# A change to a kernel

A Trainium2 kernel in raw Bass. Each change is traced through the code before it is run; then its result is given, and at the end why.

## The kernel

This version passes the check below. Parts that the changes do not touch are left out, as marked.

~~~python
from contextlib import ExitStack
import concourse.bass as bass
from concourse import mybir
F32, F16, I32, F32R = mybir.dt.float32, mybir.dt.float16, mybir.dt.int32, mybir.dt.float32r
I16, U8 = mybir.dt.int16, mybir.dt.uint8
ACT = mybir.ActivationFunctionType
ALU = mybir.AluOpType
AX = mybir.AxisListType
P = 128
N, C, IC, HID, NEXP, NE = 6250, 256, 512, 1024, 8, 100000
EPS = 1e-5
NT = -(-N // P)
NP_ = NT * P
LAST = N - (NT - 1) * P
KC, KI, KH = C // P, IC // P, HID // P
# ... lines 16 to 19 left out
PACK = 3
BASEONE, SHIFT = float(1 << 15), 8
ROUND = float(3 << 22)
ROLES = 3
SPAN = ((0, 2 * NT), (NT, 4 * NT), (3 * NT, 5 * NT))
KEYS = ROLES * WIN * NT // PACK
NWIN = -(-P // WIN)
GPB = -(-NWIN // ROLES)
# ... lines 28 to 33 left out
NG = NT - DENSE[0]
# ... lines 35 to 52 left out
EPAD = 896 * P
PHASE_ROWS = EPAD // P + 1
NROWS = PHASES * PHASE_ROWS
FAR = 8191
EW = 1024
EROWS = EPAD // EW
FULL = NE // EW // 32 * 32
assert N <= FAR and FULL + 1 == NE // EW and NE % EW
T1SCALE = 2048.0
# ... lines 62 to 69 left out
def gnn_ffn_kernel(nc, x, src, dst, w1t, g1, b1, w2t, g2, b2, fw1, fb1, fwg, fbg, fwd, fbd, out, upto=99):
    with ExitStack() as ctx:
        m = Names()
        m.sem = lambda name: ctx.enter_context(nc.semaphore(name))
# ... lines 74 to 86 left out
        def at(name, off, shape, dt):
            return nc.alloc_sbuf_tensor_at(name, shape, dt, offset=base + off)
        R1, R2, R3, R4, R5 = 0, 52224, 102400, 152576, 177664
        END = 229368 - base
        m.at = at
        m.r1, m.r2, m.r3, m.r4, m.r5 = R1, R2, R3, R4, R5
        m.x = at("x_sb", R2, [P, NT, C], F32)
        m.table1 = at("table1", R1, [P, NT, 2 * C], F16)
# ... lines 95 to 106 left out
        m.rows = at("rows", m.rows_at, [P, NT, RW], F32)
        m.w1 = at("fw1_parts", m.ff_at, [P, W1ITEMS, 2, 512], F16)
        m.end = END
        take = Place(m, R5)
        def small(name, shape, dt):
            return take(name, [P, *shape], dt)
        m.keyrem = small("keyrem", [3, WJ, WP], F32)
        m.tile_tab = m.at("tile_tab", take.next, [P, 2, 64], I32)
        m.gsrc = small("gsrc", [NG, TPG], I32)
        m.gloc = small("gloc", [NG, TPG], F32)
        m.id32 = small("id32", [P], F32)
        m.id16 = small("id16", [P], F16)
# ... lines 119 to 129 stand in the diff
        m.bn_b1 = small("bn_b1", [KI], F32)
        m.bn_g2 = small("bn_g2", [KC], F32)
        m.bn_b2 = small("bn_b2", [KC], F32)
        m.aff_a1 = small("aff_a1", [KI], F32)
# ... lines 134 to 153 left out
        m.ps = ctx.enter_context(nc.psum_tensor("ps", [P, 8, 512], F32))
        m.src_pad = nc.dram_tensor("src_pad", [EPAD], I32, kind="Internal").ap()
        m.dst_pad = nc.dram_tensor("dst_pad", [EPAD], I32, kind="Internal").ap()
        m.edge_rows = nc.dram_tensor("edge_rows", [NROWS, P], I32, kind="Internal").ap()
        m.xn_dram = nc.dram_tensor("xn_dram", [NP_, 2 * C], F16, kind="Internal").ap()
        m.w1_dram = nc.dram_tensor("w1_dram", [W1ITEMS, P, 2 * 512], F16, kind="Internal").ap()
        m.wd_dram = nc.dram_tensor("wd_dram", [WDITEMS, P, 2 * 512], F16, kind="Internal").ap()
# ... lines 161 to 164 left out
        m.s_chain, m.chained = m.sem("chain"), 0
        args = Names()
        args.x, args.src, args.dst, args.out = x, src, dst, out
# ... lines 168 to 171 left out
        lead = prepare(nc, m, args)
# ... lines 173 to 199 left out
def rsqrt(link, dve, y, v, t):
    link(dve.tensor_scalar(t.bitcast(I32), v.bitcast(I32), 1, None, ALU.arith_shift_right))
    link(dve.tensor_scalar(y.bitcast(I32), t.bitcast(I32), -1.0, float(0x5F3759DF), ALU.mult, ALU.add))
    for _ in range(3):
        link(dve.tensor_tensor(t, y, y, ALU.mult))
        link(dve.scalar_tensor_tensor(t, t, -0.5, v, ALU.mult, ALU.mult))
        last = dve.scalar_tensor_tensor(y, t, 1.5, y, ALU.add, ALU.mult)
        link(last)
def bytes_of(words):
    return words.bitcast(U8).rearrange("p j (n k) -> p j n k", k=4)
def halves_of(words):
# ... lines 211 to 218 stand in the diff
    EARLY = 3
    MOST = max(t1 - t0 for t0, t1 in SEARCH) * P
# ... lines 221 to 236 stand in the diff
    lrow, lsrc, lloc = take("lrow", [P, NR, P], I32), take("lsrc", [P, NR, P], F32), take("lloc", [P, NR, P], F32)
    pick, st, mv = take("pick", [NG, NR * P], F32), take("ln_st", [P, NT, 6], F32), take("ln_mv", [P, NT, 2], F32)
    assert take.next <= m.r3 + 37632 + GR * BT * 4 * C
    take = Place(m, m.r1 + 31232)
# ... lines 241 to 243 left out
    in_group, odd, oddf = take("in_group", [P, WJ, 2], F16), take("odd", [WP, 1], I32), take("oddf", [WP, 1], F32)
    assert take.next <= m.r2
    take = Place(m, m.work)
    nodes, nodeh = take("nodes", [P, NT], F32), take("nodeh", [P, NT], F32)
# ... lines 248 to 255 stand in the diff
    wf, wrow = take("win_f", [WP, WJ], F32), take("win_row", [WP, WJ], I32)
    row0, wn, over = take("row0", [WP, WJ], F32), take("win_n", [WP, WJ], F32), take("over", [WP, 2], F32)
    w5 = take("w5", [WP, WJ], F32)
    bi, b8, b128, bphase = (take(n, [NG, 1], I32) for n in ("b_i", "b_i8", "b_i128", "b_phase"))
# ... lines 260 to 270 stand in the diff
    s_edges, s_lrow = m.sem("a_edges"), m.sem("a_lrow")
    s_xa, s_xb, s_xtail, s_shift, s_xn, s_par = (S("a_" + n) for n in ("xa", "xb", "xtail", "shift", "xn", "par"))
    s_first, s_firstm, s_deg, s_wa, s_bs, s_rowi = (S("a_" + n) for n in ("first", "firstm", "deg", "wa", "bs", "rowi"))
    s_bc, s_col, s_idx, s_lidx, s_lsp, s_lT, s_gl = (S("a_" + n) for n in ("bc", "col", "idx", "lidx", "lsp", "lT", "gl"))
    s_over, s_overs, s_gcol, s_levels = S("a_over"), S("a_overs"), S("a_gcol"), S("a_levels")
    s_scale, s_hi, s_lo, s_out, s_gsrc = S("a_scale"), S("a_hi"), S("a_lo"), S("a_out"), S("a_gsrc")
# ... lines 277 to 326 stand in the diff
            for t in range(t0, t1):
                act.wait_ge(s_near, n + 1)
                if n >= SIGNS:
                    act.wait_ge(s_seen, n - SIGNS + 1)
# ... lines 331 to 361 stand in the diff
        pool.iota(iota_s[:, :], [[1, MOST]], base=0, channel_multiplier=0, allow_small_or_imprecise_dtypes=True).then_inc(s_const, 1)
        pool.iota(nodes[:, :], [[P, NT]], base=0, channel_multiplier=1, allow_small_or_imprecise_dtypes=True).then_inc(s_const, 1)
        pool.iota(m.iota_r[:, :], [[1, P]], base=0, channel_multiplier=0, allow_small_or_imprecise_dtypes=True).then_inc(s_const, 1)
        pool.iota(m.iota_k[:, :], [[1, KEYS]], base=0, channel_multiplier=0, allow_small_or_imprecise_dtypes=True).then_inc(s_const, 1)
        pool.memset(tri[:, :], 1.0).then_inc(s_const, 1)
# ... lines 367 to 374 stand in the diff
        pool.memset(pick[:, :], 1.0).then_inc(s_const, 1)
# ... lines 376 to 405 left out
        for j in range(WJ):
            pool.indirect_dma_start(edges[:, j, :], None, m.edge_rows,
                                    bass.IndirectOffsetOnAxis(ap=wrow[:, j:j + 1], axis=0)).then_inc(s_edges, 16)
        pool.wait_ge(s_lidx, 1)
        for c in range(NR):
            pool.indirect_dma_start(lrow[:, c, :], None, m.edge_rows,
                                    bass.IndirectOffsetOnAxis(ap=lidx[:, c:c + 1], axis=0)).then_inc(s_lrow, 16)
        pool.wait_ge(s_gsrc, 1)
        pool.wait_ge(s_out, 16 * len(STORES))
    def tensor(pe):
        def search(q):
            t0, t1 = SEARCH[q]
            pe.wait_ge(s_above, q + 1)
            for t in range(t0, t1):
# ... lines 420 to 422 left out
                for k in range(NS):
                    rows = above[:, q % 2, k, (t - t0) * P:(t - t0 + 1) * P]
# ... lines 425 to 429 left out
        pe.wait_ge(s_oh, 3)
        for k in range(NS):
            last = pe.matmul(m.ps[:, 4, 0:NT], oh_l[:, k, :], oh_h[:, k, :], start=k == 0, stop=k == NS - 1)
# ... lines 433 to 439 stand in the diff
        search(2)
# ... lines 441 to 452 left out
        pe.matmul(m.ps[:, 6, 0:NT + 1], m.ones[0:1, :], first[0:1, :], start=True, stop=True).then_inc(s_bs, 1)
# ... lines 454 to 459 stand in the diff
        last.then_inc(s_idx, 1)
# ... lines 461 to 468 stand in the diff
        for b in range(2 * PACK):
# ... lines 470 to 476 left out
        pe.wait_ge(s_keys, 2 * PACK)
        for n in range(GPB):
# ... lines 479 to 483 left out
                last.then_inc(s_lT, 1)
# ... lines 485 to 492 stand in the diff
        dve.memset(m.agg.oh_k[96:P, :, :, NT:], BASEONE)
        dve.memset(m.agg.oh_k[96:P, :, 0, 0:NT], BASEONE)
        dve.memset(m.agg.oh_k[96:P, :, 1:, 0:NT], 0.0)
        dve.memset(ones16[:, :], 1.0)
        dve.memset(m.ones[:, :], 1.0)
# ... lines 498 to 517 stand in the diff
            dve.wait_ge(s_seen, until(q))
            link(dve.scalar_tensor_tensor(first[:, t], signed[:, t], 0.5, rowf[:, t], ALU.mult, ALU.add))
        link(dve.tensor_copy(flat_hi, delta[:, :]))
        dve.tensor_tensor(flat_lo, delta[:, :], flat_hi, ALU.subtract).then_inc(s_delta, 1)
        thresholds(0)
        dve.wait_ge(s_src, 48)
        link(dve.tensor_scalar(low_i[:, :], src_i[:, :], P - 1, None, ALU.bitwise_and))
        dve.scalar_tensor_tensor(half_words[:, :, 0], src_i[:, :], 2.0, low_i[:, :], ALU.mult, ALU.subtract).then_inc(s_words, 1)
        dve.tensor_scalar(head_i[:, 0, :], heads, P - 1, None, ALU.bitwise_and)
# ... lines 527 to 564 stand in the diff
        link(dve.tensor_scalar(w128[:, :], wi[:, :], 7, None, ALU.arith_shift_right))
# ... lines 566 to 568 left out
        link(dve.tensor_copy(row0[:, :], w8[:, :]))
# ... lines 570 to 590 stand in the diff
        dve.tensor_scalar(b8[:, :], bi[:, :], 3, None, ALU.arith_shift_right)
# ... lines 592 to 597 left out
        dve.tensor_scalar(over[:NG, 1:2], b8f[:, :], float(SLOTS), None, ALU.is_gt).then_inc(s_over, 1)
        dve.sem_inc(s_col, 1)
# ... lines 600 to 607 left out
        dve.tensor_copy(gcol[:, :], spread[:, :, 1]).then_inc(s_gcol, 1)
# ... lines 609 to 615 stand in the diff
            if i == KEYS_AT:
                dve.wait_ge(s_keys, 2)
                dve.tensor_scalar(valid[:, :, :], slot_c[:, :, :], -2.25, 2.25, ALU.max, ALU.min)
                link(dve.tensor_tensor(by_half(slot_s), by_half(slot_c), in_group[:, :, :].unsqueeze(2).to_broadcast([P, WJ, NADJ, 2]), ALU.add))
# ... lines 620 to 627 left out
                dve.sem_inc(s_keyed, 1)
            if i == LISTS:
# ... lines 630 to 633 left out
                dve.sem_inc(s_lsp, 1)
            if i == INDEX:
                dve.wait_ge(s_lT, 1)
# ... lines 637 to 655 stand in the diff
class Plan:
# ... lines 657 to 670 left out
    order, at, extra = [], [], list(range(NBUILT, NG))
# ... lines 672 to 695 left out
def aggregate_tensors(m):
    a = Names()
    take = Place(m, m.work)
# ... lines 699 to 701 left out
    take = Place(m, m.r5 + PARTR * 2048)
    a.idl = take("x_idl", [P, P], F16)
    a.src, a.dst = take("x_src", [P, XT], I32), take("x_dst", [P, XT], I32)
# ... lines 705 to 707 left out
    a.at, a.at_i, a.blk_i = take("x_at", [P, 1], F32), take("x_at_i", [1, 1], I32), take("x_blk_i", [1, 1], I32)
    a.cnt, a.cnt_i, a.end = take("x_cnt", [P, NT], F32), take("x_cnt_i", [P, NT], I32), take("x_end", [P, 2, NT], F32)
    a.first, a.sel, a.pick = take("x_first", [P, NT], F32), take("x_sel", [P, NT], F32), take("x_pick", [P, NT], F32)
    a.tmp = m.tmp_d
    assert take.next <= m.r5 + PACK * WJ * WP * 4
    take = Place(m, x_at)
    a.raw, a.parts, a.xshift = take("cv_raw", [P, RAWR, 512], F32), m.at("cv_parts", m.r5, [P, PARTR, 1024], F16), a.pick
    a.s_raw, a.s_put = [m.sem(f"cv_raw{q}") for q in range(RAWR)], [m.sem(f"cv_put{q}") for q in range(PARTR)]
    a.s_xs, a.s_cvhi, a.s_cvlo, a.s_zero = m.sem("cv_xs"), m.sem("cv_hi"), m.sem("cv_lo"), m.sem("cv_zero")
    a.s_abs, a.s_tail = m.sem("cv_abs"), m.sem("cv_tail")
    a.powers = ffn_powers(m)
    S = m.sem
    a.s_oh, a.s_build, a.s_adj = S("agg_oh"), S("agg_build"), S("agg_adj")
    a.s_dense, a.s_dhi, a.s_dev, a.s_dtp, a.s_dout = S("agg_dense"), S("agg_dhi"), S("agg_dev"), S("agg_dtp"), S("agg_dout")
    a.s_gat = [S(f"agg_gat{q}") for q in range(GR)]
    a.s_kept, a.s_back = [S(f"agg_kept{q}") for q in range(3)], [S(f"agg_back{q}") for q in range(3)]
# ... lines 724 to 730 left out
def convert(m, a, args):
# ... lines 732 to 742 left out
    def load(sp, n):
# ... lines 744 to 749 left out
        if what == "abs":
            k, q = divmod(i, NEXP // 2)
            from_, to = args.fwd[2 * q:2 * q + 2, k * P:(k + 1) * P, :].rearrange("e p c -> p e c"), raw(n).rearrange("p (e c) -> p e c", c=C)
        elif what == "x":
            if i < XITEMS - 1:
                from_, to = args.x[2 * i * P:2 * (i + 1) * P, :].rearrange("(t p) c -> p t c", p=P), raw(n).rearrange("p (t c) -> p t c", c=C)
            else:
                sp.wait_ge(a.s_zero, 2)
                from_, to = args.x[(NT - 1) * P:N, :], raw(n)[:LAST, 0:C]
        elif what == "w1":
            k, half = divmod(i, 2)
            from_, to = args.fw1[k * P:(k + 1) * P, half * 512:(half + 1) * 512], raw(n)
        else:
            e, k = divmod(i, KH // 2)
            from_, to = args.fwd[e, 2 * k * P:2 * (k + 1) * P, :].rearrange("(t p) c -> p t c", p=P), raw(n).rearrange("p (t c) -> p t c", c=C)
        sp.dma_start(to, from_).then_inc(a.s_raw[n % RAWR], 16)
    def store(sp, n):
# ... lines 767 to 770 left out
        if what == "x":
            k = min(2, NT - 2 * i)
            to = m.xn_dram[2 * i * P:(2 * i + k) * P, :].rearrange("(t p) c -> p t c", p=P)
            from_ = parts(n)[:, 0:512 * k].rearrange("p (t c) -> p t c", c=512)
        else:
            to, from_ = (m.w1_dram if what == "w1" else m.wd_dram)[i, :, :], parts(n)
        sp.dma_start(to, from_).then_inc(a.s_put[(n - NABS) % PARTR], 16)
    def high(act, n):
# ... lines 779 to 800 left out
        else:
            k = i % (KH // 2)
            for t in range(2):
                last = act.activation(parts(n)[:, t * C:(t + 1) * C], raw(n)[:, t * C:(t + 1) * C], ACT.Copy,
                                      scale=m.alpha[:, 2 * k + t:2 * k + t + 1])
            last.then_inc(a.s_cvhi, 1)
    def low(dve, n):
        what, i = kind(n)
        if what == "abs":
            return
        dve.wait_ge(a.s_cvhi, n - NABS + 1)
        if what == "x":
            k = min(2, NT - 2 * i)
            out = parts(n)[:, 0:512 * k].rearrange("p (t h c) -> p t h c", h=2, c=C)
            last = dve.tensor_tensor(out[:, :, 1, :], raw(n)[:, 0:C * k].rearrange("p (t c) -> p t c", c=C), out[:, :, 0, :], ALU.subtract)
        elif what == "w1":
            last = dve.scalar_tensor_tensor(parts(n)[:, 512:], raw(n), m.w1_scale[:, 0:1], parts(n)[:, 0:512], ALU.mult, ALU.subtract)
        else:
            k = i % (KH // 2)
            for t in range(2):
                last = dve.scalar_tensor_tensor(parts(n)[:, 512 + t * C:512 + (t + 1) * C], raw(n)[:, t * C:(t + 1) * C],
                                                m.alpha[:, 2 * k + t:2 * k + t + 1], parts(n)[:, t * C:(t + 1) * C], ALU.mult, ALU.subtract)
        if what == "x" and i == XITEMS - 1 - RAWR:
            last.then_inc(a.s_tail, 1)
            dve.wait_ge(a.s_tail, 1)
            last = dve.memset(raw(n)[:, 0:C], 0.0)
            last.then_inc(a.s_zero, 1)
            dve.wait_ge(a.s_zero, 2)
            dve.sem_inc(a.s_cvlo, 1)
        else:
            last.then_inc(a.s_cvlo, 1)
# ... lines 832 to 838 left out
    last = WIN * (w % ROLES) + window(w)[2] - 1
    return c0, min(c1, (last // PACK + 1) * NT)
def one_hots(dve, m, n):
    a = m.agg
    k, g = ORDER[n // GPB], n % GPB
    some = slice(0, P - 1)
    if n >= OHR:
        dve.wait_ge(a.s_build, n - OHR + 1)
    for i in windows_of(g):
        half, j, _ = window(i)
        w, (c0, c1) = 2 * (k - NBUILT) + half, span(i)
        dve.tensor_scalar(a.oh_r[some, n % OHR, i % ROLES, :], m.iota_r[some, :], m.keyrem[some, 1, j, w:w + 1], None, ALU.is_equal)
        last = dve.tensor_scalar(a.oh_k[some, n % OHR, i % ROLES, 0:c1 - c0], m.iota_k[some, c0:c1], m.keyrem[some, 0, j, w:w + 1],
                                 m.keyrem[some, 2, j, w:w + 1], ALU.is_equal, ALU.mult)
    last.then_inc(a.s_oh, 1)
# ... lines 854 to 860 left out
        rows, keys, (c0, c1) = a.oh_r[:, n % OHR, i % ROLES, :], a.oh_k[:, n % OHR, i % ROLES, :], span(i)
        if made > c0:
            pe.matmul(bank[:, c0:made], rows, keys[:, 0:made - c0], start=False, stop=True)
        last = pe.matmul(bank[:, made:c1], rows, keys[:, made - c0:c1 - c0], start=True, stop=i == windows_of(g)[-1])
        made = c1
    last.then_inc(a.s_build, 1)
def keep_built(act, m, n):
    a = m.agg
    q, g = divmod(n, GPB)
    if g == 0 and q >= 3:
        act.wait_ge(a.s_kept[q % 3], 16 * NPIECE * (q // 3))
    act.wait_ge(a.s_build, n + 1)
    counts = m.ps[:, n % 3, 0:KEYS].bitcast(U8).rearrange("r (g c k) -> r g k c", c=NT, k=4)
    d0 = ROLES * WIN * g
    whole, rest = divmod(min(ROLES * WIN, P - d0), PACK)
    to = lambda at, wide, k: m.adj[:, q % 3, d0 + at:d0 + at + wide * k, :].rearrange("r (g k) c -> r g k c", k=k)
    last = act.activation(to(0, whole, PACK), counts[:, 0:whole, 0:PACK, :], ACT.Copy)
    if rest:
        last = act.activation(to(PACK * whole, 1, rest), counts[:, whole:whole + 1, 0:rest, :], ACT.Copy)
    last.then_inc(a.s_adj, 1)
def self_loops(dve, m, q, piece):
    a = m.agg
    d0, d1, last = PIECES[piece]
# ... lines 884 to 894 left out
def aggregate(nc, m, args, second, table, agg, dis, lead=None):
# ... lines 896 to 914 left out
    def again(eng, before, each, after=None):
# ... lines 916 to 922 left out
    def stats(dve, b):
        n = P if b < NT - 1 else LAST
        for h in range(KC):
            last = dve.bn_stats(m.stats2[:, h, b, :], agg[:, h, b * P:b * P + n])
        last.then_inc(a.s_stats, 1)
# ... lines 928 to 982 left out
    def v_again(dve):
        def before():
            def link(ins):
                ins.then_inc(a.x_init, 1)
                before.n += 1
                dve.wait_ge(a.x_init, before.n)
# ... lines 989 to 1002 left out
            for k in range(6):
                of, to, by = a.end[:, k % 2, :], a.end[:, 1 - k % 2, :], 1 << k
# ... lines 1005 to 1011 left out
            def link(ins, n):
                ins.then_inc(a.x_chain, 1)
                dve.wait_ge(a.x_chain, it * CHAIN + n)
# ... lines 1015 to 1078 left out
    def t_main(pe):
        for i in range(nd + 1):
# ... lines 1081 to 1092 left out
            for c in range(NT):
# ... lines 1094 to 1100 left out
                if c == 30 and i in TURNS:
                    TURNS[i](pe)
# ... lines 1103 to 1109 stand in the diff
                        last.then_inc(a.s_quarter, 1)
            if i < nd:
                last.then_inc(a.s_dense, 1)
    def t_again(pe):
        def each(it):
            pe.wait_ge(a.x_at, it + 1)
            pe.sem_inc(a.x_seen, 1)
# ... lines 1117 to 1128 left out
    def a_dense_lo(act, i):
        b = p.dense[i]
        act.wait_ge(a.s_dense, blk0 + i + 1)
        act.activation(m.tmp_d[:, i % 2, :], m.ps[:, 3 + i % 2, C:2 * C], ACT.Copy, scale=dis[:, b:b + 1]).then_inc(a.s_dhi, 1)
    def a_gather_lo(act, g):
        act.wait_ge(a.s_gused, bat0 + PT * (g + 1))
        act.activation(m.tmp_g[:, g % 2, :], m.ps[:, 5 + g % 2, C:2 * C], ACT.Copy, scale=dis[:, g:g + 1]).then_inc(a.s_ghi, 1)
    def a_out(act, b, at, s_tp, n, s_out):
        act.wait_ge(s_tp, n)
        act.activation(agg[:, :, b * P:(b + 1) * P], m.ps[:, 7, at:at + C].rearrange("p (h d) -> p h d", h=KC),
                       ACT.Copy).then_inc(s_out, 1)
# ... lines 1140 to 1159 left out
    def p_main(pool):
        if second:
            for sem in m.middle:
                pool.sem_clear(sem)
# ... lines 1164 to 1247 left out
    def link(ins):
        m.chained += 1
        ins.then_inc(m.s_chain, 1)
        dve.wait_ge(m.s_chain, m.chained)
    return link
def linear(nc, m, a):
    take = Place(m, m.work)
    w_hi, w_lo = take("w1_hi", [P, KC, IC], F32R), take("w1_lo", [P, KC, IC], F32R)
    u_hi, u_lo = take("u_hi", [P, 2, KC, SB], F32R), take("u_lo", [P, 2, KC, SB], F32R)
    mv, ve, mh = take("n1_mv", [P, KI, 2], F32), take("n1_ve", [P, KI], F32), take("n1_mh", [P, KI], F32)
    rs, tmp = take("n1_rs", [P, KI], F32), take("n1_tmp", [P, KI], F32)
# ... lines 1259 to 1261 left out
    take = Place(m, m.r4)
# ... lines 1263 to 1266 left out
    S = m.middle_sem
# ... lines 1268 to 1278 left out
    STORES = [(t, t + 7) for t in range(0, NT - 7, 7)] + [(NT - 7, NT - 3), (NT - 3, NT)]
# ... lines 1280 to 1336 left out
            def low(s, par):
                dve.wait_ge(s_uhi, s + 1)
                dve.tensor_tensor(u_lo[:, par, :, :], m.agg1[:, :, cols1(s)], u_hi[:, par, :, :].bitcast(F32),
                                  ALU.subtract).then_inc(s_ulo, 1)
            def stats(s):
                dve.wait_ge(s_h, 2 * s + (2 + 4))
                for f in range(KI):
                    last = dve.bn_stats(m.stats1[:, f, bass.ds(s, 1), :].rearrange("p a b -> p (a b)"), h_of[f // 2][:, f % 2, cols1(s)])
                return last
# ... lines 1346 to 1477 left out
def finish_gnn(nc, m, a):
    RT, GT = 12, 4
# ... lines 1480 to 1482 left out
    take = Place(m, m.work)
    mv2 = take("mv2", [P, KC, 2], F32)
    e2, ve2, mh, rs2 = take("e2", [P, 1], F32), take("ve2", [P, KC], F32), take("mh2", [P, NT], F32), take("rs2", [P, KC], F32)
    a2, b2, tmp = take("a2", [P, KC], F32), take("b2c", [P, KC], F32), take("tmp2", [P, KC], F32)
    st3, mv3 = take("st3", [P, NT, 6], F32), take("mv3", [P, NT, 2], F32)
    ve3, rs3, shift3 = take("ve3", [P, NT], F32), take("rs3", [P, NT], F32), take("shift3", [P, NT], F32)
    S = m.sem
# ... lines 1490 to 1522 left out
        for q, (t0, k) in enumerate(groups):
# ... lines 1524 to 1529 left out
        link = chain_on(m, dve)
# ... lines 1531 to 1547 left out
        def stats(g):
            t0, k = pairs[g]
            q = t0 // GT
            dve.wait_ge(s_x1, g + 1)
            for i in range(t0, t0 + k):
                dve.bn_stats(st3[:, i, :], m.rows[:, i, 0:C]).then_inc(s_sum, 1)
            if t0 + k == sum(groups[q]):
                first, n = groups[q]
                t = slice(first, first + n)
                dve.wait_ge(s_sum, first + n)
                for i in range(first, first + n):
                    last = dve.bn_aggr(mv3[:, i, :], st3[:, i, :])
                link(last)
                dve.tensor_scalar(ve3[:, t], mv3[:, t, 1], XSCALE ** -2, EPS * XSCALE ** -2, ALU.mult, ALU.add).then_inc(s_ve3, 1)
# ... lines 1562 to 1593 left out
        def normalise(q):
            t0, k = groups[q]
            act.wait_ge(s_shift3, q + 1)
            for i in range(t0, t0 + k):
                act.activation(m.rows[:, i, 0:C], m.rows[:, i, 0:C], ACT.Identity, bias=shift3[:, i:i + 1], scale=rs3[:, i:i + 1]).then_inc(m.s_normed, 1)
# ... lines 1599 to 1609 left out
        for g, (t0, k) in enumerate(pairs):
# ... lines 1611 to 1629 left out
    lead = Names()
    lead.sync, lead.gpsimd, lead.vector, lead.scalar, lead.tensor = sync, gpsimd, vector, scalar, tensor
    return lead
def ffn_bounds(m, a):
    raw = m.at("w1f_abs", m.r1 + 20480, [P, KC, HID], F32)
    take = Place(m, m.r1 + 28672)
    wg_abs, babs = take("wg_abs", [P, KH, NEXP], F32), take("babs", [P, KH], F32)
    S = m.short_sem
# ... lines 1638 to 1650 left out
        link = chain_on(m, dve)
# ... lines 1652 to 1665 left out
    asum, rb, prod, low, one, inv = m.pw_asum, m.pw_rb, m.pw_prod, m.pw_low, m.pw_one, m.pw_inv
# ... lines 1667 to 1674 left out
        link = chain_on(m, dve)
# ... lines 1676 to 1707 left out
QT, HFR, HRING = 4, 4, 6
# ... lines 1709 to 1721 left out
    take = Place(m, m.work + 6144)
# ... lines 1723 to 1727 left out
def gate(nc, m, a, lead):
    rows = m.rows
    wg, bg = m.gw.wg, m.gw.bg
    take = Place(m, m.gw.next)
    tri, ones16 = take("tri", [P, P], F16), take("ones16", [P, P], F16)
# ... lines 1733 to 1743 left out
    limit, after, mine = take("limit", [64, NEXP], F32), take("after", [64, NEXP], F32), take("mine", [64, NEXP], F32)
    before, most, table = take("before", [64, 1], F32), take("most", [64, 1], F32), take("table", [64, 2], F32)
# ... lines 1746 to 1750 left out
    take = Place(m, m.ff_at + 8192)
# ... lines 1752 to 1762 left out
    S = m.sem
# ... lines 1764 to 1768 left out
    (s_const, s_oh, s_rk, s_slot, s_init, s_choose, s_place, s_lgfree, s_now, s_pow, s_prob, s_padded, s_table, s_tableT) = (S("i_" + n) for n in (
        "const", "oh", "rk", "slot", "init", "choose", "place", "lgfree", "now", "pow", "prob", "padded", "table", "tableT"))
# ... lines 1771 to 1773 left out
    tiles = lambda i: min(QT, NT - QT * i)
# ... lines 1775 to 2022 left out
            def low(c):
                i, h = divmod(c, KH)
                wide = tiles(i) * P
                if h in POOL_HIGH:
                    dve.wait_ge(s_phigh, c + 1 - highs_by_act(c + 1))
                else:
                    dve.wait_ge(s_ahigh, highs_by_act(c + 1))
                if c >= HRING:
                    dve.wait_ge(s_mix, c - HRING + 1)
                dve.scalar_tensor_tensor(h_lo[:, c % HRING, 0:wide], hf[:, c % HFR, 0:wide], m.beta[:, h:h + 1], h_hi[:, c % HRING, 0:wide],
                                         ALU.mult, ALU.subtract).then_inc(s_low, 1)
# ... lines 2034 to 2161 left out
BODY = 8
HB = BODY // 2
def experts(nc, m, a):
    back = m.at("back", m.rows_at, [P, HB, 4, KH, 32], F32)
    assert 4 * HB * HID <= 16 * RW * 4
    take = Place(m, m.rows_at + 24 * RW * 4)
# ... lines 2168 to 2171 left out
    take = Place(m, m.ff_at + 8192)
# ... lines 2173 to 2175 left out
    S = m.sem
# ... lines 2177 to 2179 left out
    s_kept = [S(f"j_kept{q}") for q in range(BODY)]
# ... lines 2181 to 2299 left out
~~~

## The check

Each version is built for the chip and then run in the instruction-level simulator with its race detector on. The run must end, and the outputs must be finite and agree with the reference within bounds. A version can fail by a data race, a semaphore race, a deadlock, NaN or inf, wrong values, a read of memory that it has not written, or a refusal by the build. The simulator fills memory that was never written with NaN and refuses most reads of bytes that still belong to an earlier tile.

## Change 1, to the kernel above

~~~diff
--- before.py
+++ after.py
@@ -119,11 +119,11 @@
         m.iota_r = small("iota_r", [P], F16)
         m.iota_k = small("iota_k", [KEYS], F16)
         m.ones = small("ones", [P], F32)
-        m.disP = small("disP", [NT], F32)
+        m.roots = small("roots", [2, NT], F32)
+        m.disP, m.rstd = m.roots[:, 0, :], m.roots[:, 1, :]
         m.disA = small("disA", [NT], F32)
         m.dis2 = small("dis2", [NT], F32)
         m.mean = small("mean", [NT], F32)
-        m.rstd = small("rstd", [NT], F32)
         m.levels = small("levels", [1], I32)
         m.bstart = small("bstart", [NT + 1], F32)
         m.bn_g1 = small("bn_g1", [KI], F32)
@@ -211,8 +211,9 @@
     return words.bitcast(I16).rearrange("p j (n k) -> p j n k", k=2)
 def prepare(nc, m, a):
     HP = EROWS
-    SEG, SIGNS = 256, 8
-    NS = EW // SEG
+    SW, SEG, SIGNS = 784, 196, 8
+    NS = SW // SEG
+    TAIL = NE - (P - 1) * SW
     NR = -(-NG * TPG // P)
     NL = NG * TPG
     SEARCH = [(NBUILT, NBUILT + 10), (NBUILT + 10, NBUILT + 20), (NBUILT + 20, NT), (0, 10), (10, NBUILT)]
@@ -221,16 +222,16 @@
     until = lambda q: sum(t1 - t0 for t0, t1 in SEARCH[:q + 1])
     scales = ffn_bounds(m, a)
     at = lambda name, off, shape, dt: m.at(name, off, shape, dt)
-    dst_e, src_i = at("dst_e", m.r1, [HP, SEG + EW], I32), at("src_i", m.r1 + 5120, [HP, EW], I32)
-    words = at("words", m.r1 + 9216, [HP, EW], I32)
-    d_hi, d_lo = at("d_hi", m.r1 + 13312, [HP, NS, SEG], F16), at("d_lo", m.r1 + 15360, [HP, NS, SEG], F16)
-    oh_l, oh_h = at("oh_l", m.r1 + 17408, [HP, NS, P], F16), at("oh_h", m.r1 + 18432, [HP, NS, NT], F16)
-    below = at("below", m.r1 + 18848, [HP, NS, NT], F16)
-    low_i, delta = at("low_i", m.r3, [HP, EW], I32), at("delta", m.r3 + 4096, [HP, EW], F32)
-    iota_s = at("iota_s", m.r3 + 8192, [P, MOST], F16)
-    above = at("above", m.r3 + 12544, [HP, 2, NS, MOST], F16)
-    signs = at("signs", m.r3 + 33024, [P, SIGNS, SEG], F16)
-    assert MOST * 2 <= 12544 - 8192 and 12544 + 4 * NS * MOST <= 33024
+    dst_e, dst_i = at("dst_e", m.r1, [P, SEG + SW], I32), at("dst_i", m.r1 + 3936, [HP, EW], I32)
+    src_i, words = at("src_i", m.r1 + 8032, [HP, EW], I32), at("words", m.r1 + 12128, [HP, EW], I32)
+    d_hi, d_lo = at("d_hi", m.r1 + 16224, [P, NS, SEG], F16), at("d_lo", m.r1 + 17792, [P, NS, SEG], F16)
+    low_i, delta = at("low_i", m.r3, [HP, EW], I32), at("delta", m.r3 + 4096, [P, SW], F32)
+    iota_s = at("iota_s", m.r3 + 7232, [P, MOST], F16)
+    above = at("above", m.r3 + 9792, [P, 2, NS, MOST], F16)
+    signs = at("signs", m.r3 + 30272, [P, SIGNS, SEG], F16)
+    oh_l, oh_h = at("oh_l", m.r3 + 33408, [P, NS, P], F16), at("oh_h", m.r3 + 34432, [P, NS, NT], F16)
+    below = at("below", m.r3 + 34848, [P, NS, NT], F16)
+    assert TAIL > 0 and NS * SEG == SW and MOST * 2 <= 9792 - 7232 and 9792 + 4 * NS * MOST <= 30272
     take = Place(m, m.r3 + 37632)
     edges, keyw, lowf = take("edges", [WP, WJ, P], I32), take("keyw", [WP, WJ, P], F32), take("lowf", [WP, WJ, P], F32)
     chunkf = take("chunkf", [WP, WJ, P], F32)
@@ -248,8 +249,8 @@
     rowf, signed, first = take("nrowf", [P, NT], F32), take("signed", [P, NT], F32), take("first", [P, NT + 1], F32)
     tri, ones16, hist = take("tri", [P, P], F16), take("ones16", [P, P], F16), take("hist", [P, NT], F16)
     step, lastrow = take("step", [P, P], F32), take("lastrow", [1, P], F32)
-    head_i, head_f = take("head_i", [HP, 2, NS], I32), take("head_f", [HP, 2, NS], F32)
-    head, head_q = take("head", [HP, NS], F32), take("head_q", [HP, len(SEARCH), NS], F32)
+    head_i, head_f = take("head_i", [P, 2, NS], I32), take("head_f", [P, 2, NS], F32)
+    head, head_q = take("head", [P, NS], F32), take("head_q", [P, len(SEARCH), NS], F32)
     sel, firstm = take("sel", [P, WJ], F32), take("firstm", [P, NADJ + 1, 2], F32)
     wa = take("win_a", [WP, WJ + 1], F32)
     wi, w8, w128, phase = (take(n, [WP, WJ], I32) for n in ("win_i", "win_i8", "win_i128", "win_phase"))
@@ -260,11 +261,11 @@
     b8f, bf = take("b_8f", [NG, 1], F32), take("b_f", [NG, 1], F32)
     col, gm = take("col", [NG, 2], F32), take("gm", [NG, 1], F32)
     nth, lidx, gcol = take("nth", [P, NR], F32), take("lidx", [P, NR], I32), take("gcol", [P, NR], F32)
-    deg, tmp = take("deg", [P, NT], F32), take("rs_tmp", [P, NT], F32)
-    vare = take("vare", [P, NT], F32)
-    shift, scale = take("t1_shift", [P, NT], F32), take("t1_scale", [P, NT], F32)
+    squares, tmp = take("squares", [P, 2, NT], F32), take("rs_tmp", [P, 2, NT], F32)
+    shift, gain = take("t1_shift", [P, NT], F32), take("t1_gain", [P, NT], F32)
     assert take.next <= m.work + 8192
     S = m.short_sem
+    s_dsti, s_xd = S("a_dsti"), S("a_xd")
     s_pad, s_dst, s_src, s_words, s_rows, s_kept = (S("a_" + n) for n in ("pad", "dst", "src", "words", "rows", "kept"))
     s_const, s_group, s_oh, s_hist, s_histS, s_cnt = (S("a_" + n) for n in ("const", "group", "oh", "hist", "histS", "cnt"))
     s_nodeh, s_delta, s_above, s_near, s_seen = (S("a_" + n) for n in ("nodeh", "delta", "above", "near", "seen"))
@@ -277,50 +278,51 @@
     s_keyw, s_lowf, s_keyt, s_keys, s_keyed = S("a_keyw"), S("a_lowf"), S("a_keyt"), S("a_keys"), S("a_keyed")
     planes = (slot_c, chunk_t, m.keyrem[:, 1, :, :])
     half_words = words[:, :].bitcast(I16).rearrange("p (n k) -> p n k", k=2)
-    STORES = [(t, min(t + 7, NT)) for t in range(0, NT, 7)]
+    GT = 7
+    STORES = [(t, min(t + GT, NT)) for t in range(0, NT, GT)]
+    BY_DVE = 3
     NEAR = (0, 1, 2, 7)
     KPART = ((0, 8), (8, WJ))
     KBANK = (3, 4, 5, 7, 0, 1)
-    BY_ACT = 12
-    COPIES, TURNED, RESTS, WEIGHTS, TEMPS = 8, 13, 16, 20, 30
-    KEYW, KEYS_AT, LISTS, INDEX = 6, 12, 26, 36
-    HOTS, KEPT = [16 + 3 * n for n in range(GPB)], [21 + 3 * n for n in range(GPB)]
-    assert KEPT[-1] < NT
+    COPIES, TURNED, RESTS, WEIGHTS, TEMPS = 1, 2, 3, 2, 4
+    KEYW, KEYS_AT, LISTS, INDEX = 1, 4, 6, 6
+    HOTS = {4: (0,), 5: (1, 2, 3), 6: (4, 5, 6), 7: (7, 8)}
+    KEPT = {4: (0,), 5: (1, 2, 3), 6: (4, 5, 6)}
+    AFTER = (7, 8)
+    assert len(STORES) == 7 and NT % GT == 0
     def sync(sp):
-        sp.dma_start(dst_e[0:FULL, SEG:], a.dst[0:FULL * EW].rearrange("(p n) -> p n", n=EW)).then_inc(s_dst, 16)
-        sp.dma_start(dst_e[1:FULL, 0:SEG], bass.AP(a.dst.tensor, EW - SEG, [[EW, FULL - 1], [1, SEG]])).then_inc(s_dst, 16)
-        sp.wait_ge(s_pad, 3)
-        sp.dma_start(dst_e[FULL:FULL + 1, SEG:], a.dst[FULL * EW:(FULL + 1) * EW].rearrange("(p n) -> p n", n=EW)).then_inc(s_dst, 16)
-        sp.dma_start(dst_e[FULL + 1:FULL + 2, SEG:SEG + NE - (FULL + 1) * EW],
-                     a.dst[(FULL + 1) * EW:NE].rearrange("(p n) -> p n", p=1)).then_inc(s_dst, 16)
-        sp.dma_start(dst_e[FULL:FULL + 2, 0:SEG], bass.AP(a.dst.tensor, FULL * EW - SEG, [[EW, 2], [1, SEG]])).then_inc(s_dst, 16)
-        sp.dma_start(src_i[0:FULL, :], a.src[0:FULL * EW].rearrange("(p n) -> p n", n=EW)).then_inc(s_src, 16)
-        sp.dma_start(src_i[FULL:FULL + 1, :], a.src[FULL * EW:(FULL + 1) * EW].rearrange("(p n) -> p n", n=EW)).then_inc(s_src, 16)
-        sp.dma_start(src_i[FULL + 1:FULL + 2, 0:NE - (FULL + 1) * EW],
-                     a.src[(FULL + 1) * EW:NE].rearrange("(p n) -> p n", p=1)).then_inc(s_src, 16)
-        scales[0](nc, sp)
+        rows = lambda of, n, p0, p1: of[p0 * n:p1 * n].rearrange("(p n) -> p n", n=n)
+        sp.dma_start(dst_e[0:96, SEG:], rows(a.dst, SW, 0, 96)).then_inc(s_dst, 16)
+        sp.dma_start(dst_e[1:P, 0:SEG], bass.AP(a.dst.tensor, SW - SEG, [[SW, P - 1], [1, SEG]])).then_inc(s_dst, 16)
+        sp.wait_ge(s_pad, 2)
+        sp.dma_start(dst_e[96:P - 1, SEG:], rows(a.dst, SW, 96, P - 1)).then_inc(s_dst, 16)
+        sp.dma_start(dst_e[P - 1:P, SEG:SEG + TAIL], a.dst[(P - 1) * SW:NE].rearrange("(p n) -> p n", p=1)).then_inc(s_dst, 16)
+        sp.dma_start(dst_i[0:FULL, :], rows(a.dst, EW, 0, FULL)).then_inc(s_dsti, 16)
+        sp.dma_start(src_i[0:FULL, :], rows(a.src, EW, 0, FULL)).then_inc(s_src, 16)
+        sp.wait_ge(s_pad, 4)
+        for of, to, sem in ((a.dst, dst_i, s_dsti), (a.src, src_i, s_src)):
+            sp.dma_start(to[FULL:FULL + 1, :], rows(of, EW, FULL, FULL + 1)).then_inc(sem, 16)
+            sp.dma_start(to[FULL + 1:FULL + 2, 0:NE - (FULL + 1) * EW], of[(FULL + 1) * EW:NE].rearrange("(p n) -> p n", p=1)).then_inc(sem, 16)
+        for i in range(6):
+            sp.dma_start(m.x[:, 8 * i:8 * i + 8, :], a.x[1024 * i:1024 * (i + 1), :].rearrange("(t p) c -> p t c", p=P)
+                         ).then_inc(s_xa if i < 3 else s_xb, 16)
+        sp.wait_ge(s_xtail, 1)
+        sp.dma_start(m.x[:LAST, NT - 1, :], a.x[(NT - 1) * P:N, :]).then_inc(s_xb, 16)
         sp.wait_ge(s_words, 2)
-        sp.wait_ge(s_xa, 16 * 3)
         to = bass.AP(m.edge_rows.tensor, P, [[EW, HP], [PHASE_ROWS * P - ROW, PHASES], [1, EW]])
         sp.dma_start(to, words[:, :].unsqueeze(1).to_broadcast([HP, PHASES, EW])).then_inc(s_rows, 16)
-        sp.dma_start(m.dst_pad.rearrange("(p n) -> p n", n=EW), dst_e[:, SEG:]).then_inc(s_kept, 16)
+        sp.dma_start(m.dst_pad.rearrange("(p n) -> p n", n=EW), dst_i[:, :]).then_inc(s_kept, 16)
         sp.dma_start(m.src_pad.rearrange("(p n) -> p n", n=EW), src_i[:, :]).then_inc(s_kept, 16)
+        scales[0](nc, sp)
         with nc.allow_non_contiguous_dma("batch norm's parameters to partitions"):
             for to, par in ((m.bn_g1, a.g1), (m.bn_b1, a.b1), (m.bn_g2, a.g2), (m.bn_b2, a.b2)):
                 sp.dma_start(to[:, :], par.rearrange("(f p) -> p f", p=P)).then_inc(s_par, 16)
         for t0, t1 in STORES:
-            sp.wait_ge(s_lo, t1)
+            sp.wait_ge(s_lo, t1 // GT)
             store_table(sp, m, m.table1, t0, t1, s_out)
         sp.wait_ge(s_par, 64)
         sp.wait_ge(s_kept, 32)
     def scalar(act):
-        act.wait_ge(s_dst, 80)
-        act.wait_ge(s_src, 48)
-        for i in range(6):
-            act.dma_start(m.x[:, 8 * i:8 * i + 8, :], a.x[1024 * i:1024 * (i + 1), :].rearrange("(t p) c -> p t c", p=P)
-                          ).then_inc(s_xa if i < 3 else s_xb, 16)
-        act.wait_ge(s_xtail, 1)
-        act.dma_start(m.x[:LAST, NT - 1, :], a.x[(NT - 1) * P:N, :]).then_inc(s_xb, 16)
         act.wait_ge(s_nodeh, 1)
         n = 0
         for t0, t1 in SEARCH:
@@ -331,31 +333,39 @@
                 act.activation(signs[:, n % SIGNS, :], m.ps[:, NEAR[n % 4], 0:SEG], ACT.Sign, bias=nodeh[:, t:t + 1], scale=-1.0,
                                accum_out=signed[:, t:t + 1]).then_inc(s_seen, 1)
                 n += 1
-        act.wait_ge(s_shift, 1)
-        for i in range(NT - BY_ACT, NT):
-            act.activation(m.x[:, i, :], m.x[:, i, :], ACT.Identity, bias=shift[:, i:i + 1], scale=m.rstd[:, i:i + 1]).then_inc(s_xn, 1)
         act.wait_ge(s_bs, 1)
         act.activation(m.bstart[:, :], m.ps[:, 6, 0:NT + 1], ACT.Copy).then_inc(s_bs, 1)
+        def normalise(g):
+            t0, t1 = STORES[g]
+            for i in range(t0 + BY_DVE, t1):
+                last = act.activation(m.x[:, i, :], m.x[:, i, :], ACT.Identity, bias=shift[:, i:i + 1], scale=gain[:, i:i + 1])
+            last.then_inc(s_xn, 1)
+        act.wait_ge(s_shift, 1)
+        normalise(0)
         act.wait_ge(s_kept, 32)
         act.wait_ge(s_rows, 16)
-        act.wait_ge(s_xn, BY_ACT)
-        act.wait_ge(s_scale, 1)
-        for i in range(NT):
-            if i == COPIES:
+        for g, (t0, t1) in enumerate(STORES):
+            if g + 1 < len(STORES):
+                normalise(g + 1)
+            if g == COPIES:
                 act.wait_ge(s_edges, 16 * WJ)
                 act.activation(chunkf[:, :, :], bytes_of(edges[:, :, :])[:, :, :, 1], ACT.Copy).then_inc(s_lowf, 1)
                 act.activation(lowf[:, :, :], bytes_of(edges[:, :, :])[:, :, :, 0], ACT.Copy).then_inc(s_lowf, 1)
-            for b in range(0, 4) if i == TURNED else range(4, 2 * PACK) if i == RESTS else ():
+            for b in range(0, 4) if g == TURNED else range(4, 2 * PACK) if g == RESTS else ():
                 j0, j1 = KPART[b % 2]
                 act.wait_ge(s_keyt, b + 1)
                 act.activation(planes[b // 2][:, j0:j1, :], m.ps[:, KBANK[b], 0:(j1 - j0) * WP].rearrange("e (k p) -> e k p", p=WP), ACT.Copy).then_inc(s_keys, 1)
-            if i == WEIGHTS:
+            if g == WEIGHTS:
                 act.wait_ge(scales[4], 2)
-            if i == TEMPS:
+            if g == TEMPS:
                 act.wait_ge(s_keyed, 1)
-            if i in KEPT:
-                keep_built(act, m, KEPT.index(i))
-            act.activation(m.table1[:, i, :C], m.x[:, i, :], ACT.Copy, scale=scale[:, i:i + 1]).then_inc(s_hi, 1)
+            for n in KEPT.get(g, ()):
+                keep_built(act, m, n)
+            act.wait_ge(s_xd, g + 1)
+            act.wait_ge(s_xn, g + 1)
+            act.activation(m.table1[:, t0:t1, :C], m.x[:, t0:t1, :], ACT.Copy).then_inc(s_hi, 1)
+        for n in AFTER:
+            keep_built(act, m, n)
         act.wait_ge(s_lT, 1)
         act.activation(m.gloc[:, :, :].rearrange("p g j -> p (g j)"), m.ps[:, 5, 0:NL], ACT.Copy).then_inc(s_gl, 1)
     def gpsimd(pool):
@@ -367,8 +377,8 @@
         pool.wait_ge(s_const, 5)
         pool.affine_select(out=tri[:, :], in_=tri[:, :], compare_op=ALU.is_ge, fill=0.0,
                            base=-1, pattern=[[1, P]], channel_multiplier=-1).then_inc(s_const, 1)
-        pool.wait_ge(s_dst, 80)
-        pool.tensor_copy(half_words[:, :, 1], dst_e[:, SEG:]).then_inc(s_words, 1)
+        pool.wait_ge(s_dsti, 48)
+        pool.tensor_copy(half_words[:, :, 1], dst_i[:, :]).then_inc(s_words, 1)
         for mat in (sel, m.id32, m.id16, step, lastrow):
             pool.memset(mat[:, :], 0.0).then_inc(s_const, 1)
         pool.memset(firstm[:, :, :], 0.0).then_inc(s_const, 1)
@@ -433,7 +443,7 @@
         last.then_inc(s_hist, 1)
         search(1)
         for k in range(NS):
-            pe.matmul(m.ps[:, 5, 0:NT], ones16[:HP, :], below[:, k, :], start=k == 0, stop=False)
+            pe.matmul(m.ps[:, 5, 0:NT], ones16[:, :], below[:, k, :], start=k == 0, stop=False)
         pe.wait_ge(s_const, 6)
         pe.wait_ge(s_histS, 1)
         pe.matmul(m.ps[:, 5, 0:NT], tri[:, :], hist[:, :], start=False, stop=True).then_inc(s_cnt, 1)
@@ -454,6 +464,8 @@
         pe.wait_ge(s_seen, NT)
         pe.matmul(m.ps[:NG, 7, 0:1], first[0:1, 0:NG], m.ones[0:1, 0:1], start=True, stop=True)
         pe.matmul(m.ps[:NG, 7, 1:2], first[0:1, 1:NG + 1], m.ones[0:1, 0:1], start=True, stop=True).then_inc(s_bc, 1)
+        pe.wait_ge(s_bs, 2)
+        scales[1](pe)
         pe.wait_ge(s_col, 1)
         for c in range(NR):
             last = pe.matmul(m.ps[:, 7, 8 + 2 * c:10 + 2 * c], pick[:, c * P:(c + 1) * P], col[:, :], start=True, stop=True)
@@ -461,8 +473,6 @@
         pe.wait_ge(s_over, 2)
         pe.matmul(m.ps[:1, 2, 100:101], over[:, 0:1], m.ones[:WP, 0:1], start=True, stop=False)
         pe.matmul(m.ps[:1, 2, 100:101], over[:NG, 1:2], m.ones[:NG, 0:1], start=False, stop=True).then_inc(s_overs, 1)
-        pe.wait_ge(s_bs, 2)
-        scales[1](pe)
         pe.wait_ge(s_scale, 1)
         pe.wait_ge(s_gcol, 1)
         pe.wait_ge(s_keyw, 1)
@@ -485,8 +495,9 @@
             build_group(pe, m, n)
     def vector(dve):
         link = chain_on(m, dve)
-        dve.memset(dst_e[FULL:HP, :], FAR).then_inc(s_pad, 1)
+        dve.memset(dst_e[96:P, SEG + TAIL:], FAR).then_inc(s_pad, 1)
         dve.memset(dst_e[0:1, 0:SEG], 0).then_inc(s_pad, 1)
+        dve.memset(dst_i[FULL:HP, :], FAR).then_inc(s_pad, 1)
         dve.memset(src_i[FULL:HP, :], 0).then_inc(s_pad, 1)
         dve.memset(m.x[:, NT - 1, :], 0.0).then_inc(s_xtail, 1)
         dve.memset(m.agg.oh_r[96:P, :, :, :], 1.0)
@@ -498,20 +509,20 @@
         link(dve.memset(first[:, NT:NT + 1], float(NE)))
         dve.wait_ge(s_const, 2)
         dve.tensor_scalar(nodeh[:, :], nodes[:, :], -0.5, None, ALU.add).then_inc(s_nodeh, 1)
-        dve.wait_ge(s_dst, 80)
+        dve.wait_ge(s_dst, 64)
         heads = dst_e[:, SEG:].rearrange("p (k n) -> p k n", n=SEG)[:, :, 0]
         link(dve.tensor_copy(head[:, :], heads))
         link(dve.memset(head[0:1, 0:1], -1.0))
         for q, (t0, t1) in enumerate(SEARCH):
             dve.tensor_scalar(head_q[:, q, :], head[:, :], -float(t0 * P), None, ALU.add)
-        link(dve.tensor_tensor(delta[:, :], dst_e[:, SEG:], dst_e[:, 0:EW], ALU.subtract))
+        link(dve.tensor_tensor(delta[:, :], dst_e[:, SEG:], dst_e[:, 0:SW], ALU.subtract))
         flat_hi, flat_lo = (t[:, :, :].rearrange("p k n -> p (k n)") for t in (d_hi, d_lo))
         def thresholds(q):
             t0, t1 = SEARCH[q]
             if q >= 2:
                 dve.wait_ge(s_near, until(q - 2))
             for k in range(NS):
-                last = dve.tensor_scalar(above[:, q % 2, k, 0:(t1 - t0) * P], iota_s[:HP, 0:(t1 - t0) * P], head_q[:, q, k:k + 1], None, ALU.is_gt)
+                last = dve.tensor_scalar(above[:, q % 2, k, 0:(t1 - t0) * P], iota_s[:, 0:(t1 - t0) * P], head_q[:, q, k:k + 1], None, ALU.is_gt)
             last.then_inc(s_above, 1)
         def counted(q):
             t = slice(*SEARCH[q])
@@ -527,38 +538,37 @@
         link(dve.tensor_scalar(head_i[:, 1, :], heads, 7, None, ALU.arith_shift_right))
         link(dve.tensor_copy(head_f[:, :, :], head_i[:, :, :]))
         dve.wait_ge(s_const, 4)
-        wide = lambda k, n: head_f[:, k, :].unsqueeze(2).to_broadcast([HP, NS, n])
-        dve.tensor_tensor(oh_l[:, :, :], wide(0, P), m.iota_r[:HP, :].unsqueeze(1).to_broadcast([HP, NS, P]), ALU.is_equal).then_inc(s_oh, 1)
-        high = m.iota_k[:HP, 0:NT].unsqueeze(1).to_broadcast([HP, NS, NT])
+        wide = lambda k, n: head_f[:, k, :].unsqueeze(2).to_broadcast([P, NS, n])
+        dve.tensor_tensor(oh_l[:, :, :], wide(0, P), m.iota_r[:, :].unsqueeze(1).to_broadcast([P, NS, P]), ALU.is_equal).then_inc(s_oh, 1)
+        high = m.iota_k[:, 0:NT].unsqueeze(1).to_broadcast([P, NS, NT])
         dve.tensor_tensor(oh_h[:, :, :], wide(1, NT), high, ALU.is_equal).then_inc(s_oh, 1)
         dve.tensor_tensor(below[:, :, :], wide(1, NT), high, ALU.is_lt).then_inc(s_oh, 1)
         thresholds(1)
+        def stats(t0, t1):
+            for i in range(t0, t1):
+                last = dve.bn_stats(st[:, i, :], m.x[:, i, :])
+            return last
+        dve.wait_ge(s_xa, 16 * 3)
+        stats(0, 6)
         dve.wait_ge(s_hist, 1)
         dve.tensor_copy(hist[:, :], m.ps[:, 4, 0:NT]).then_inc(s_histS, 1)
         thresholds(2)
-        scales[2](dve)
-        dve.wait_ge(s_xa, 16 * 3)
-        for i in range(24):
-            last = dve.bn_stats(st[:, i, :], m.x[:, i, :])
-            if i == 12:
-                thresholds(3)
+        stats(6, 16)
+        thresholds(3)
         dve.wait_ge(s_cnt, 1)
         link(dve.tensor_scalar(rowf[:, :], m.ps[:, 5, 0:NT], -1.0, 0.0, ALU.add, ALU.max))
         link(dve.tensor_scalar(rowf[:, :], rowf[:, :], float(SEG), float(SEG // 2), ALU.mult, ALU.add))
+        stats(16, 24)
+        thresholds(4)
         dve.wait_ge(s_xb, 16 * 4)
-        for i in range(24, NT):
-            last = dve.bn_stats(st[:, i, :], m.x[:, i, :])
-        link(last)
-        thresholds(4)
+        stats(24, 27)
         for q in range(EARLY):
             counted(q)
         dve.wait_ge(s_const, 15)
         for s in range(2):
             half = slice(HALF * s, HALF * (s + 1))
             dve.tensor_copy(firstm[half, :, s], first[half, NBUILT:]).then_inc(s_firstm, 1)
-        for i in range(NT):
-            last = dve.bn_aggr(mv[:, i, :], st[:, i, :])
-        link(last)
+        stats(27, 36)
         dve.wait_ge(s_wa, 1)
         link(dve.tensor_copy(wi[:, :], m.ps[:WP, 3, 0:WJ]))
         dve.tensor_scalar(w8[:, :], wi[:, :], 3, None, ALU.arith_shift_right)
@@ -570,21 +580,24 @@
         link(dve.tensor_copy(wa[:, :], m.ps[:WP, 3, 0:WJ + 1]))
         link(dve.scalar_tensor_tensor(wn[:, :], row0[:, :], float(-ROW), wa[:, 1:WJ + 1], ALU.mult, ALU.add))
         dve.tensor_scalar(wn[:, :], wn[:, :], float(P - 1), None, ALU.is_gt, ALU.add, accum_out=over[:, 0:1]).then_inc(s_over, 1)
-        dve.tensor_copy(m.mean[:, :], mv[:, :, 0])
-        link(dve.tensor_scalar(vare[:, :], mv[:, :, 1], EPS, None, ALU.add))
-        rsqrt(link, dve, m.rstd[:, :], vare[:, :], tmp[:, :])
-        link(dve.scalar_tensor_tensor(shift[:, :], mv[:, :, 0], -1.0, m.rstd[:, :], ALU.mult, ALU.mult))
-        dve.sem_inc(s_shift, 1)
-        for i in range(NT - BY_ACT):
-            last = dve.tensor_scalar(m.x[:, i, :], m.x[:, i, :], m.rstd[:, i:i + 1], shift[:, i:i + 1], ALU.mult, ALU.add)
-        link(last)
+        stats(36, 42)
         for q in range(EARLY, len(SEARCH)):
             counted(q)
         dve.sem_inc(s_first, 1)
+        link(stats(42, NT))
+        for i in range(NT):
+            last = dve.bn_aggr(mv[:, i, :], st[:, i, :])
+        link(last)
+        scales[2](dve)
+        dve.tensor_copy(m.mean[:, :], mv[:, :, 0])
+        dve.tensor_scalar(squares[:, 1, :], mv[:, :, 1], EPS, None, ALU.add)
         dve.wait_ge(s_deg, 1)
-        link(dve.tensor_scalar(deg[:, :], m.ps[:, 3, 0:NT], 1.0, None, ALU.add))
-        rsqrt(link, dve, m.disP[:, :], deg[:, :], tmp[:, :])
-        dve.tensor_scalar(scale[:, :], m.disP[:, :], T1SCALE, None, ALU.mult).then_inc(s_scale, 1)
+        link(dve.tensor_scalar(squares[:, 0, :], m.ps[:, 3, 0:NT], 1.0, None, ALU.add))
+        dve.sem_inc(s_scale, 1)
+        rsqrt(link, dve, m.roots[:, :, :], squares[:, :, :], tmp[:, :, :])
+        link(dve.scalar_tensor_tensor(gain[:, :], m.disP[:, :], T1SCALE, m.rstd[:, :], ALU.mult, ALU.mult))
+        link(dve.scalar_tensor_tensor(shift[:, :], m.mean[:, :], -1.0, gain[:, :], ALU.mult, ALU.mult))
+        dve.sem_inc(s_shift, 1)
         dve.tensor_scalar(m.disA[:, :], m.disP[:, :], 1.0 / T1SCALE, None, ALU.mult)
         dve.wait_ge(s_bc, 1)
         link(dve.tensor_copy(bi[:, :], m.ps[:NG, 7, 0:1]))
@@ -609,7 +622,15 @@
         dve.wait_ge(s_overs, 1)
         dve.tensor_scalar(m.levels[0:1, 0:1], m.ps[:1, 2, 100:101], 1.0, 1.0, ALU.min, ALU.add).then_inc(s_levels, 1)
         by_half = lambda t: t[:, :, :].rearrange("e j (k h) -> e j k h", h=2)
-        for i in range(NT):
+        def low(g):
+            t0, t1 = STORES[g]
+            dve.wait_ge(s_hi, g + 1)
+            dve.tensor_tensor(m.table1[:, t0:t1, C:], m.x[:, t0:t1, :], m.table1[:, t0:t1, :C], ALU.subtract).then_inc(s_lo, 1)
+        for i in range(len(STORES) + 1):
+            if i < len(STORES):
+                for t in range(STORES[i][0], STORES[i][0] + BY_DVE):
+                    last = dve.tensor_scalar(m.x[:, t, :], m.x[:, t, :], gain[:, t:t + 1], shift[:, t:t + 1], ALU.mult, ALU.add)
+                last.then_inc(s_xd, 1)
             if i == KEYW:
                 dve.wait_ge(s_edges, 16 * WJ)
                 dve.tensor_tensor(keyw[:, :, :], halves_of(edges[:, :, :])[:, :, :, 1], w5[:, :].unsqueeze(2).to_broadcast([WP, WJ, P]), ALU.subtract).then_inc(s_keyw, 1)
@@ -637,19 +658,19 @@
                 dve.tensor_copy(m.gsrc[:, :, :].rearrange("p g j -> p (g j)"), m.ps[:, 4, 0:NL]).then_inc(s_gsrc, 1)
             if i in HOTS:
                 dve.wait_ge(s_keys, 2 * PACK)
-                one_hots(dve, m, HOTS.index(i))
+            for n in HOTS.get(i, ()):
+                one_hots(dve, m, n)
             if i == WEIGHTS - 1:
                 scales[3](dve)
                 dve.sem_inc(scales[4], 1)
-            dve.wait_ge(s_hi, i + 1)
-            dve.scalar_tensor_tensor(m.table1[:, i, C:], m.x[:, i, :], scale[:, i:i + 1], m.table1[:, i, :C],
-                                     ALU.mult, ALU.subtract).then_inc(s_lo, 1)
+            if i > 0:
+                low(i - 1)
         for piece in range(NPIECE):
             self_loops(dve, m, 0, piece)
         dve.wait_ge(s_gl, 1)
     lead = Names()
     lead.sync, lead.scalar, lead.gpsimd, lead.tensor, lead.vector = sync, scalar, gpsimd, tensor, vector
-    lead.s_lo = s_lo
+    lead.s_lo, lead.tiles = s_lo, GT
     return lead
 def store_table(sp, m, table, t0, t1, s_out):
     sp.dma_start(m.table_dram[t0 * P:t1 * P, :].rearrange("(t p) c -> p t c", p=P), table[:, t0:t1, :]).then_inc(s_out, 16)
@@ -1103,7 +1124,7 @@
                 if c in (6, 22, 38) and (6, 22, 38).index(c) < len(mine):
                     gather_batch(pe, mine[(6, 22, 38).index(c)])
                 if i == 0 and lead:
-                    pe.wait_ge(lead.s_lo, c + 1)
+                    pe.wait_ge(lead.s_lo, c // lead.tiles + 1)
                 if i < nd:
                     last = pe.matmul(acc, adj[:, :, c], table[:, c, :], start=c == 0, stop=c == NT - 1)
                     if second and c in QUARTERS:
~~~

### Trace

**Step 1, hunks in order.**
- `m.roots` [2, NT] holds `disP` and `rstd` as views.
- SW=784, SEG=196, NS=4, TAIL=100000-127*784=432.
- New r1/r3 layout. `dst_e` becomes [P,980], and `dst_i` is new.
- `head*`, `squares`, `tmp`, `gain` change size or appear. Semaphores `s_dsti` and `s_xd` are new.
- GT=7 and BY_DVE=3. The schedule constants are re-based to 7 groups.
- `sync`: new loads; x loads move here from ACT; `scales[0]` moves later.
- `scalar`: `s_bs` first, then `normalise(g)`, then one copy per group.
- Pool copies `dst_i`.
- PE: `ones16[:, :]`; `scales[1]` moves earlier.
- DVE: pads, spread statistics, joint rsqrt, per-group normalise and `low`.
- `lead.tiles` and the wait in `t_main`.

**Step 2, layout.** In r1, `dst_e` is 980*4=3920 (room 3936), `dst_i` 3936..8032, `src_i` ..12128, `words` ..16224, `d_hi` 1568 to 17792, `d_lo` to 19360. This stays below `w1f_abs` at 20480. In r3, `delta` is 4096..7232. The old assert, with SEARCH ranges of 10 tiles, gives MOST=1280: `iota_s` 2560 to 9792, `above` 16*1280=20480 to 30272, `signs` 3136 to 33408, `oh_l` to 34432, `oh_h` to 34824, `below` 34848..35240, under 37632. Both inequalities in the assert hold with equality. The tiles in the work area grow by 1176-980=196 bytes before padding; its total cannot be formed, and the growth is small.

**Step 3, loading and padding.** `sp.wait_ge(s_pad, 2)` covers the memsets of `dst_e[96:P, 628:]` and `dst_e[0:1, 0:SEG]`. Rows 96..126 are overwritten only after that; row 127 gets columns 196..627 and keeps FAR beyond. The shifted load reads at most 588+126*784+195=99567, in bounds. The first `dst_e` load covers rows 0..95 from column 196 and touches neither memset. `s_dst` reaches 4*16=64, matching `dve.wait_ge(s_dst, 64)`. `s_dsti` and `s_src` each reach 48. `s_pad` 4 precedes the overwrites of rows 96 and 97 in `dst_i` and `src_i`; the first loads stop at row 95. Every byte read is written.

**Step 4, does the search stay right with 512 segments?** Segments are flat, 784p+196k, and `delta` subtracts the element 196 back, so the telescoping holds. Row 0 subtracts 0. The last segment of row 127 has head 8191; `head_q` is then at least 8191-40*128, over 1279, so it is never selected. The counts use `oh_*` with high=63, outside 0..48. `rowf` uses SEG and SEG//2=98, with signed sums in ±196. The values are right. `ones16[:, :]`, `oh_l`, `above` and `d_hi` all span 128 written partitions.

**Step 5, early waits on DVE and PE.** `thresholds(2)` needs `s_near` 10, `thresholds(3)` 20, and `thresholds(4)` the end of search 2. PE reaches these from `s_above` 1..3, and ACT's sign loop needs only `s_nodeh` and `s_near`. `s_hist` follows search 0. `s_cnt` follows `s_histS`, issued before DVE waits on it. No cycle.

**Step 6, statistics.** Tiles 0..23 follow `s_xa` 48 and tiles 24..48 follow `s_xb` 64 (three loads plus the tail). The ranges 0-6-16-24-27-36-42-49 cover all. `link(stats(42, NT))` precedes `bn_aggr`, which is linked before `mv` is read. The Trainium skill warns that DVE's drain does not make same-engine read-after-write safe. `squares[:, 1, :]` is unlinked, but the following link on `squares[:, 0, :]` waits for a later DVE instruction on a FIFO engine, before rsqrt reads. `gain` and `shift` are both linked.

**Step 7, numbers.** x becomes x*gain - mean*gain with gain = disP*2048*rstd, so hi=f16(x) and lo=x-hi equal the old pair up to rounding. Does later code need unscaled `m.x`? `convert` reloads `args.x` and makes its own copy, with `a.xshift` present; no printed later read of `m.x` exists.

**Step 8, x and the table.** DVE writes tiles t0..t0+2 and ACT t0+3..t0+6. ACT waits `s_xd` g+1 and its own `s_xn` g+1 before the copy. `low(g)` waits `s_hi` g+1, which follows both. The stores wait `t1 // GT` = 1..7; the matmuls wait c//7+1, so c=48 gives 7.

**Step 9, the table overwrites r1.** Group 0 covers bytes 0..7167 and group 1 7168..14335: `dst_e`, `dst_i`, `src_i`, `words`. ACT waits `s_kept` 32 and `s_rows` 16, and `s_xd` follows DVE's reads of `dst_e`. Group 2 (14336..21503) covers `d_hi`/`d_lo`, whose last matmuls ACT itself consumed, and `w1f_abs`, guarded by `scales[4]` 2 at g=2. Group 4 (28672..35839) meets the temporaries at 31232, guarded by `s_keyed` at TEMPS=4, after RESTS=3 wrote the planes.

**Step 10, deadlock among late loops.**
- DVE i=1: `s_keyw`, `scales[3]`, then `low(0)` needing `s_hi` 1. ACT g=0 gives it from `s_xd` 1.
- ACT g=1 gives `s_lowf`; g=2 waits `s_keyt` 1..4 and `scales[4]`, already issued at i=1; g=3 gives `s_keys` 5 and 6.
- DVE i=4: `s_xd` 5, `s_keyed`, one-hot 0, then `low(3)` needing `s_hi` 4 from ACT g=3, which needs only `s_xd` 4.
- ACT g=4 keeps build 0. DVE i=5 issues one-hots 1..3 before `low(4)`. ACT g=5 keeps 1..3.
- DVE i=6: `s_lsp`, then INDEX waits `s_lT`, and only afterwards one-hots 4..6. Does PE make the list transposes before build 4? The condition in PE's `for n in range(GPB)` is left out. The old order had one-hots 0..3 before LISTS=26 and 4 at 28, which fits n=4; a later n would deadlock here, and the printed lines do not show one.
- After that, ACT g=6 keeps 4..6, DVE i=7 issues 7 and 8, `low(6)` needs `s_hi` 7, and AFTER keeps 7 and 8. `self_loops` follows.

**Step 11, moved `scales[1]`.** It still follows `pe.wait_ge(s_bs, 2)`. DVE's `scales[2]` precedes DVE's `s_bc` wait and needs nothing PE issues after `scales[1]`; `scales[0]` on SP likely waits for nothing that PE issues there either. Its bank is left out; the `s_bs` wait points to bank 6, while DVE reads bank 7. `s_scale` now follows the linked read of bank 3, so the key transposes may reuse that bank.

**Step 12, operands.** `m.disP` and `m.rstd` are slices of a tensor, and further slicing is of a kind the code uses (`heads`). The dict `HOTS` supports `in` and `get`; no printed use indexes it as a list. The group copy is [P,7,256], 1792 elements, SBUF to SBUF.

**Step 13, weighing.** No fault is shown. The riskiest access is the group copies into r1 over the live temporaries, closed by `act.wait_ge(s_keyed, 1)` at g=4 and `act.wait_ge(scales[4], 2)` at g=2. The remaining doubt is INDEX in the same trip as LISTS, a possible deadlock, and the bank of `scales[1]`. The forecast is a pass.

Verdict before the run: it passes the check (chance of passing: 75 in 100).

### Result

The version passed the check. It also gave the right result on a Trainium2 chip.

## Why change 1 passed

A near version failed with a data race:

~~~text
RaceCondition: Single-core race (core 0)
READ(wg_abs_130) without proper synchronization with prior op WRITE(wg_abs_130) which is DVE instruction #171, but this READ is only synchronized with DVE instructions through #169.
Prior Instruction I-426 : DVE TensorScalarPtr wait:S[h_b1]>=32 out=[dt.float32@wg_abs_130_set:[[64, 128], [1, 64]]] in=[dt.float32@wg_abs_130_set:[[64, 128], [1, 64]], -1, dt.float32@wg_abs_130_set:[[64, 128], [1, 64]]] op0=AluOpType.mult reverse0=False op1=AluOpType.max reverse1=False apply_transpose=False is_tensor_scalar_addr=False is_scalar_tensor_tensor=True is_tensor_tensor_scan=False negate_second_output=False  update:S[chain]++1
[cut]
~~~

From that version to this one:

~~~diff
--- before.py
+++ after.py
@@ -588,6 +588,6 @@
         for i in range(NT):
             last = dve.bn_aggr(mv[:, i, :], st[:, i, :])
+        link(last)
         scales[2](dve)
-        link(last)
         dve.tensor_copy(m.mean[:, :], mv[:, :, 0])
         dve.tensor_scalar(squares[:, 1, :], mv[:, :, 1], EPS, None, ALU.add)
~~~

The easiest place to break is `scales[2](dve)`, now called between the `bn_aggr` loop and the reads of `mv`. `ffn_bounds` takes its own `link = chain_on(m, dve)`, but every such link shares `m.chained` and `m.s_chain`. `link` does `m.chained += 1`, puts `then_inc` on the given instruction, and emits `dve.wait_ge(m.s_chain, m.chained)` at the point of call. The rule, from this code: an instruction must be linked before any later chained instruction takes a number.

Here `link(last)` stands directly before `scales[2](dve)`, so increments and wait values follow the same order.

In the near version `link(last)` came afterwards. The last `bn_aggr`, already issued, gained an increment that the waits emitted inside `scales[2]` had not counted. Each of those waits was therefore met one increment early. The message shows it: instruction #171 writes `wg_abs_130` with `update:S[chain]++1`, and the READ is synchronized only through #169. The reader is not printed; likely it is the next DVE step in `scales[2]`.

The Trainium skill says that DVE's drain does not make a same-engine read-after-write safe, so the wait is needed. The near version on a chip: not run. Before the change `link(last)` likewise directly followed the `bn_aggr` loop, and `scales[2](dve)` was called earlier.

The trace in hindsight. Step 10 has one false clause: it says that ACT g=3 "needs only `s_xd` 4", but with `RESTS` at 3 ACT also waits there for `s_keyt` 5 and 6, which PE gives. Step 4's "Row 0 subtracts 0" holds only for that row's first segment, and step 5 leaves out the sign loop's wait on ACT's own `s_seen`. Step 6 came nearest to the deciding point: "`bn_aggr`, which is linked before `mv` is read" is true, but the near version satisfies that too. What matters is that the link precedes `scales[2](dve)`, and no step tested the shared count. Step 9 is incomplete: `words` ends at 16224, 1888 bytes into group 2, still under the `s_rows` wait.

Step 10's INDEX order rested on a left-out PE condition and a guess that it is n=4; the completed run settles that doubt as no deadlock. Step 11 guessed the bank of `scales[1]` and what `scales[0]` waits on from left-out lines; the pass shows no checker conflict, and the chip run gave the right result.

To carry over. When a change moves a helper call on an engine whose links share one running count, check that every earlier instruction receives its link before the helper emits its own. A late `then_inc` on an issued instruction shifts all waits on that count in between.
